# Reworked last step and tail: transpose order, part semaphore, accumulator evacuation on the Scalar engine, and per-half scaling

A Trainium2 kernel in raw Bass, reviewed for correctness before it was run.

## The reference

~~~python
import numpy as np
import jax
import jax.numpy as jnp
def _softmax(x, axis=-1):
    return jax.nn.softmax(x, axis=axis)
def _gelu(x):
    return jax.nn.gelu(x, approximate=True)
def _silu(x):
    return jax.nn.silu(x)
def _sigmoid(x):
    return jax.nn.sigmoid(x)
def _layernorm(x, axis=-1, eps=1e-05):
    m = jnp.mean(x, axis=axis, keepdims=True)
    v = jnp.var(x, axis=axis, keepdims=True)
    return (x - m) / jnp.sqrt(v + eps)
def _scatter_add(tgt, idx, src, axis=0):
    return tgt.at[idx].add(src)
def _segment_sum(src, seg, n):
    return jax.ops.segment_sum(src, seg, n)
kernel_name = 'mk_rec_standalone_d1_rec_r8_07ea0b'
def setup_inputs(seed: int=0):
    np.random.seed(seed)
    _w = jnp.asarray
    def _rec_inputs():
        import jax
        import jax.numpy as jnp
        _rk = jax.random.key(seed)
        r_inputs = jax.random.uniform(jax.random.fold_in(_rk, 1), (1024, 12500), jnp.float32, 0.0, 1)
        return r_inputs
    r_inputs = _rec_inputs()
    def _L0_rec_setup():
        import jax, jax.numpy as jnp
        import numpy as np
        BATCH = 256
        BUCKETS = 12500
        DIM = 64
        key = jax.random.key(seed)
        k1, k2 = jax.random.split(key)
        inputs = jax.random.uniform(k1, (BATCH, BUCKETS), dtype=jnp.float32)
        embeddings = jax.random.normal(k2, (BUCKETS, DIM), dtype=jnp.float32)
        return {'inputs': inputs, 'embeddings': embeddings}
    _L0_rec_all = _L0_rec_setup()
    _L0_rec_in = {k: v for k, v in _L0_rec_all.items() if k in ('embeddings',)}
    del _L0_rec_all
    return {'r_inputs': r_inputs, 'L0_rec_embeddings': _L0_rec_in['embeddings']}
def reference(r_inputs, L0_rec_embeddings):
    import jax
    import jax.numpy as jnp
    def _L0_rec_ref(inputs, embeddings):
        import jax, jax.numpy as jnp
        import numpy as np
        BATCH = 256
        BUCKETS = 12500
        DIM = 64
        out = jnp.matmul(inputs, embeddings)
        s = jnp.sum(inputs, axis=-1, keepdims=True)
        out = jnp.where(s > 0, out / s, jnp.zeros_like(out))
        return out
    y = _L0_rec_ref(r_inputs, L0_rec_embeddings)
    return y
_drawn_inputs = setup_inputs
def setup_inputs(seed=0):
    import zlib
    import numpy as np
    out = dict(_drawn_inputs(seed))
    spreads = {}
    factors = {}
    for name, (base, spread) in spreads.items():
        noise = np.random.default_rng([zlib.crc32(name.encode()), seed]).standard_normal(out[name].shape)
        drawn = base * np.exp(spread * noise) if base else spread * noise
        out[name] = jnp.asarray(drawn.astype(out[name].dtype))
    for name, factor in factors.items():
        out[name] = (out[name] * factor).astype(out[name].dtype)
    return out
~~~

## The kernel before

This version passed the check below.

~~~python
import concourse.bass as bass
from concourse import mybir
from contextlib import ExitStack
def rec_kernel(nc: bass.Bass, x: bass.AP, emb: bass.AP, out: bass.AP):
    fp32 = mybir.dt.float32
    bf16 = mybir.dt.bfloat16
    u32 = mybir.dt.uint32
    ALU = mybir.AluOpType
    ACT = mybir.ActivationFunctionType
    AX = mybir.AxisListType
    BATCH, BUCKETS = x.shape
    DIM = emb.shape[1]
    P = 128
    ROWS = 32
    QUARTERS = P // ROWS
    QCOLS = BUCKETS // QUARTERS
    PAIR = 2 * ROWS
    PAIRS = 7
    CHUNKS = 2 * PAIRS
    COLS = PAIRS * PAIR
    STEPS = -(-QCOLS // COLS)
    LAST = STEPS - 1
    LAST_COLS = QCOLS - LAST * COLS
    LAST_FULL = LAST_COLS // PAIR
    LAST_REST = LAST_COLS % PAIR
    TILES = 4
    GROUPS = BATCH // ROWS // TILES
    TROWS = GROUPS * ROWS
    ALONE = 4
    BLOCKS = BATCH // P
    LOOPED = 6
    PARTS = [(4, 7), (0, 2), (2, 4)]
    SLOTS = STEPS + 1
    assert LOOPED == LAST and LOOPED % 2 == 0 and QCOLS * QUARTERS == BUCKETS
    x_view = x.rearrange("(g r) (i k) -> i r g k", r=ROWS, i=QUARTERS)
    def emb_rows(i, start, pairs):
        a = i * QCOLS + start
        return emb[bass.ds(a, pairs * PAIR), :].rearrange("(q r t) d -> r q (t d)", r=ROWS, t=2)
    ctx = ExitStack()
    with ctx:
        def sb(name, shape, dt=fp32):
            return ctx.enter_context(nc.sbuf_tensor(name, shape, dt))
        def ps(name):
            return ctx.enter_context(nc.psum_tensor(name, [P, 512], fp32))
        def sem(name):
            return ctx.enter_context(nc.semaphore(name))
        x_all = sb("x_all", [P, TILES * GROUPS, COLS])
        xt = [x_all[:, GROUPS * k:GROUPS * (k + 1), :] for k in range(TILES)]
        tt = [sb(f"transposed{k}", [P, CHUNKS, TROWS]) for k in range(TILES)]
        et = [sb(f"emb{n}", [P, PAIRS, 2 * DIM]) for n in range(2)]
        e_last = sb("emb_last", [P, PAIRS, 2 * DIM])
        dump = sb("dump", [P, GROUPS, COLS], bf16)
        folded = sb("folded", [P, 2, GROUPS, 2 * PAIR])
        table_dump = sb("table_dump", [P, 1])
        partial = sb("partial_sums", [P, SLOTS, TILES * GROUPS])
        quarter_sums = sb("quarter_sums", [P, TILES * GROUPS])
        ident = sb("ident", [P, P])
        fold = sb("fold", [P, ROWS])
        zeros = sb("zeros", [P, TROWS], bf16)
        acc_sb = [sb(f"acc_sb{h}", [P, TROWS]) for h in range(2)]
        inverse = sb("inverse", [P, BLOCKS])
        positive = sb("positive", [P, BLOCKS], u32)
        scaled = sb("scaled", [P, BLOCKS, DIM])
        result = sb("result", [P, BLOCKS, DIM])
        acc = [ps(f"acc{h}") for h in range(2)]
        sum_ps = ps("sum_ps")
        flip = ps("flip")[:, :].rearrange("p (b d) -> p b d", d=DIM)
        x_landed = [[sem(f"x_landed{q}_{k}") for k in range(TILES)] for q in range(2)]
        part_landed = [[sem(f"part_landed{h}_{m}") for m in range(len(PARTS))] for h in range(2)]
        e_landed = [sem(f"e_landed{n}") for n in range(2)]
        e_last_landed = sem("e_last_landed")
        tile_transposed = sem("tile_transposed")
        tile_summed = sem("tile_summed")
        half_multiplied = [sem(f"half_multiplied{h}") for h in range(2)]
        zeros_ready = sem("zeros_ready")
        pads_ready = sem("pads_ready")
        pad_cleared = sem("pad_cleared")
        ident_zeroed = sem("ident_zeroed")
        ident_ready = sem("ident_ready")
        fold_ready = sem("fold_ready")
        quarters_ready = sem("quarters_ready")
        sums_folded = sem("sums_folded")
        scale_ready = sem("scale_ready")
        part_summed = sem("part_summed")
        fold_step = sem("fold_step")
        acc_copied = [sem(f"acc_copied{h}") for h in range(2)]
        flipped = sem("flipped")
        result_zeroed = sem("result_zeroed")
        scaled_ready = sem("scaled_ready")
        result_ready = sem("result_ready")
        stored = sem("stored")
        block = ctx.enter_context(nc.Block())
        LOWER, UPPER = (1, 0), (2, 3)
        def tile_landed(eng, k, done):
            eng.wait_ge(x_landed[0][k], done)
            eng.wait_ge(x_landed[1][k], done)
        def held(eng, value):
            return value if isinstance(value, int) else eng.snap(value)
        def load_x(eng, quarters, k, start, cols=COLS):
            for i in quarters:
                eng.dma_start(xt[k][ROWS * i:ROWS * (i + 1), :, 0:cols],
                              x_view[i, :, GROUPS * k:GROUPS * (k + 1), bass.ds(start, cols)]
                              ).then_inc(x_landed[quarters is UPPER][k], 16)
        def part_cols(m):
            q0, q1 = PARTS[m]
            return q0 * PAIR, min(q1 * PAIR, LAST_COLS)
        def load_part(eng, h, m):
            c0, c1 = part_cols(m)
            g = slice(2 * GROUPS * h, 2 * GROUPS * (h + 1))
            for i in (0, 2, 1, 3):
                eng.dma_start(x_all[ROWS * i:ROWS * (i + 1), g, c0:c1],
                              x_view[i, :, g, LAST * COLS + c0:LAST * COLS + c1]
                              ).then_inc(part_landed[h][m], 16)
        OTHERS = (part_cols(1)[0], part_cols(2)[1])
        WIDE = part_cols(1)[1]
        def load_e(eng, n, start):
            for i in reversed(range(QUARTERS)):
                eng.dma_start(et[n][ROWS * i:ROWS * (i + 1), :, :],
                              emb_rows(i, start, PAIRS)).then_inc(e_landed[n], 16)
        def load_e_last(eng):
            eng.wait_ge(pads_ready, 1)
            for i in range(QUARTERS):
                p = ROWS * i
                start = LAST * COLS
                eng.dma_start(e_last[p:p + ROWS, 0:LAST_FULL, :],
                              emb_rows(i, start, LAST_FULL)).then_inc(e_last_landed, 16)
                row = i * QCOLS + start + LAST_FULL * PAIR
                both = LAST_REST // 2
                eng.dma_start(e_last[p:p + both, LAST_FULL, :],
                              emb[row:row + 2 * both, :].rearrange("(r t) d -> r (t d)", t=2)
                              ).then_inc(e_last_landed, 16)
                if LAST_REST % 2:
                    eng.dma_start(e_last[p + both:p + both + 1, LAST_FULL, 0:DIM],
                                  emb[row + 2 * both:row + 2 * both + 1, :]).then_inc(e_last_landed, 16)
        def slot_free(eng, done):
            eng.wait_ge(tile_transposed, done)
            eng.wait_ge(tile_summed, done)
        def load_last_step(eng, parts):
            for h in range(2):
                slot_free(eng, 4 * (LAST - 1) + 2 * h + 2)
                for m in parts:
                    load_part(eng, h, m)
        E_LAST = 16 * QUARTERS * (2 + LAST_REST % 2)
        def store(eng, h):
            b = slice(BLOCKS // 2 * h, BLOCKS // 2 * (h + 1))
            eng.wait_ge(result_ready, h + 1)
            eng.dma_start(out.rearrange("(b p) d -> p b d", p=P)[:, b, :], result[:, b, :]).then_inc(stored, 16)
        @block.sync
        def _(sp):
            load_x(sp, LOWER, 0, 0)
            load_e(sp, 0, 0)
            for k in range(1, TILES):
                load_x(sp, LOWER, k, 0)
            load_e_last(sp)
            def next_step(s, n):
                start = held(sp, (s + 1) * COLS)
                e_free = held(sp, s + 1)
                for k in range(TILES):
                    slot_free(sp, held(sp, 4 * s + k + 1))
                    load_x(sp, LOWER, k, start)
                    if k == 1:
                        sp.wait_ge(half_multiplied[1], e_free)
                        load_e(sp, 1 - n, start)
            with sp.Fori(0, LOOPED // 2 - 1, 1) as two:
                for n in range(2):
                    next_step(two * 2 + n, n)
            next_step(LAST - 2, 0)
            load_last_step(sp, (0, 1))
            store(sp, 0)
            sp.wait_ge(stored, 32)
        @block.scalar
        def _(act):
            def sum_columns(k, slot, c0, c1):
                for n in range(GROUPS):
                    last = nc.scalar.activation(dump[:, n, 0:c1 - c0], xt[k][:, n, c0:c1], ACT.Copy,
                                                accum_out=partial[:, bass.ds(slot, 1), GROUPS * k + n])
                last.then_inc(tile_summed, 1)
            act.wait_ge(zeros_ready, 1)
            nc.scalar.activation(table_dump[:], zeros[:, 0:1], ACT.Copy)
            with act.Fori(0, LOOPED, 1) as s:
                landed = held(act, 32 * (s + 1))
                for k in range(TILES):
                    done = held(act, 4 * s + k + 1)
                    tile_landed(act, k, landed)
                    sum_columns(k, s, 0, COLS)
                    act.wait_ge(tile_summed, done)
            for h in range(2):
                act.wait_ge(part_landed[h][0], 64)
                for n, k in enumerate((2 * h, 2 * h + 1)):
                    sum_columns(k, LAST, *part_cols(0))
                    act.wait_ge(tile_summed, 4 * LAST + 3 * h + n + 1)
                act.wait_ge(part_landed[h][1], 64)
                act.wait_ge(part_landed[h][2], 64)
                sum_columns(2 * h, LAST + 1, *OTHERS)
                act.wait_ge(tile_summed, 4 * LAST + 3 * h + 3)
            act.wait_ge(half_multiplied[1], STEPS + 1)
            nc.scalar.copy(acc_sb[1][:], acc[1][:, 0:TROWS]).then_inc(acc_copied[1], 1)
            store(act, 1)
        @block.gpsimd
        def _(pool):
            nc.gpsimd.memset(e_last[:, LAST_FULL, :], 0.0).then_inc(pads_ready, 1)
            for k in range(TILES):
                load_x(pool, UPPER, k, 0)
            nc.gpsimd.memset(zeros[:], 0.0).then_inc(zeros_ready, 1)
            nc.gpsimd.memset(result[:], 0.0).then_inc(result_zeroed, 1)
            nc.gpsimd.memset(ident[:], 0.0).then_inc(ident_zeroed, 1)
            pool.wait_ge(ident_zeroed, 1)
            nc.gpsimd.affine_select(out=ident[:], in_=ident[:], compare_op=ALU.not_equal, fill=1.0, base=0,
                                    pattern=[[-1, P]], channel_multiplier=1).then_inc(ident_ready, 1)
            with pool.Fori(0, LOOPED - 1, 1) as s:
                start = held(pool, (s + 1) * COLS)
                for k in range(TILES):
                    slot_free(pool, held(pool, 4 * s + k + 1))
                    load_x(pool, UPPER, k, start)
            load_last_step(pool, (2,))
            for h in range(2):
                k = 2 * h + 1
                (a, _), (b, _) = part_cols(1), part_cols(2)
                pool.wait_ge(part_landed[h][1], 64)
                pool.wait_ge(part_landed[h][2], 64)
                nc.gpsimd.tensor_tensor(folded[:, h], xt[k][:, :, a:a + WIDE], xt[k][:, :, b:b + WIDE],
                                        ALU.add).then_inc(fold_step, 1)
                pool.wait_ge(fold_step, 2 * h + 1)
                nc.gpsimd.tensor_tensor(folded[:, h, :, 0:WIDE // 2], folded[:, h, :, 0:WIDE // 2],
                                        folded[:, h, :, WIDE // 2:WIDE], ALU.add).then_inc(fold_step, 1)
        @block.vector
        def _(dve):
            def transpose_tile(k):
                nc.vector.transpose(
                    tt[k][:].rearrange("p j (n c) -> p n j c", c=ROWS),
                    xt[k].rearrange("p n (q r t) -> p (n q) t r", t=2, r=ROWS)).then_inc(tile_transposed, 1)
            def clear_pad(k):
                nc.vector.memset(xt[k][:, :, LAST_COLS:COLS], 0.0).then_inc(pad_cleared, 1)
            dve.wait_ge(ident_ready, 1)
            nc.vector.tensor_reduce(fold[:], ident[:].rearrange("p (i r) -> p r i", r=ROWS),
                                    AX.X, ALU.add).then_inc(fold_ready, 1)
            with dve.Fori(0, LOOPED, 1) as s:
                landed = held(dve, 32 * (s + 1))
                free = held(dve, s + 1)
                for k in range(TILES):
                    tile_landed(dve, k, landed)
                    if k % 2 == 0:
                        dve.wait_ge(half_multiplied[k // 2], free)
                    transpose_tile(k)
            def transpose_part(h, m):
                q0, q1 = PARTS[m]
                dve.wait_ge(part_landed[h][m], 64)
                if m == 0:
                    for k in (2 * h, 2 * h + 1):
                        nc.vector.memset(xt[k][:, :, LAST_COLS:COLS], 0.0).then_inc(pad_cleared, 1)
                    dve.wait_ge(half_multiplied[h], STEPS)
                    dve.wait_ge(pad_cleared, 2 * h + 2)
                for k in (2 * h, 2 * h + 1):
                    for t in range(2):
                        last = nc.vector.transpose(
                            tt[k][:, 2 * q0 + t:2 * q1:2, :].rearrange("p q (n c) -> p n q c", c=ROWS),
                            xt[k][:, :, q0 * PAIR:q1 * PAIR].rearrange("p n (q r t) -> p t n q r",
                                                                       t=2, r=ROWS)[:, t])
                    last.then_inc(tile_transposed, 1)
            def over_block(t, b):
                return t[:, b].unsqueeze(2).broadcast_to((P, BLOCKS // 2, DIM))
            def sum_folded(h):
                k = 2 * h + 1
                dve.wait_ge(fold_step, 2 * h + 2)
                nc.vector.tensor_reduce(partial[:, LAST + 1, GROUPS * k:GROUPS * (k + 1)],
                                        folded[:, h, :, 0:WIDE // 2], AX.X, ALU.add).then_inc(part_summed, 1)
            for h in range(2):
                for m in range(len(PARTS)):
                    transpose_part(h, m)
            sum_folded(0)
            dve.wait_ge(half_multiplied[0], STEPS + 1)
            nc.vector.tensor_copy(acc_sb[0][:], acc[0][:, 0:TROWS]).then_inc(acc_copied[0], 1)
            sum_folded(1)
            dve.wait_ge(tile_summed, 4 * LAST + 6)
            dve.wait_ge(part_summed, 2)
            nc.vector.tensor_reduce(quarter_sums[:], partial[:].rearrange("p s g -> p g s"),
                                    AX.X, ALU.add).then_inc(quarters_ready, 1)
            dve.wait_ge(sums_folded, 1)
            nc.vector.reciprocal(inverse[:], sum_ps[:, 0:BLOCKS]).then_inc(scale_ready, 1)
            nc.vector.tensor_scalar(positive[:], sum_ps[:, 0:BLOCKS], 0.0, None, ALU.is_gt).then_inc(scale_ready, 1)
            dve.wait_ge(flipped, 1)
            dve.wait_ge(scale_ready, 2)
            halves = [slice(0, BLOCKS // 2), slice(BLOCKS // 2, BLOCKS)]
            for b in halves:
                nc.vector.tensor_tensor(scaled[:, b, :], flip[:, b, :], over_block(inverse, b),
                                        ALU.mult).then_inc(scaled_ready, 1)
            dve.wait_ge(result_zeroed, 1)
            for h, b in enumerate(halves):
                dve.wait_ge(scaled_ready, h + 1)
                nc.vector.copy_predicated(result[:, b, :], over_block(positive, b),
                                          scaled[:, b, :]).then_inc(result_ready, 1)
        @block.tensor
        def _(pe):
            def multiply(h, e, chunks=range(CHUNKS), tiles=(0, 1), final=False):
                for j in chunks:
                    for a in tiles:
                        mm = nc.tensor.matmul(acc[h][64 * a:64 * a + 64, 0:TROWS],
                                              e[:, j // 2, DIM * (j % 2):DIM * (j % 2 + 1)],
                                              tt[2 * h + a][:, j, :],
                                              start=False, stop=final and j == chunks[-1])
                return mm
            pe.wait_ge(zeros_ready, 1)
            for h in range(2):
                for a in range(2):
                    mm = nc.tensor.matmul(acc[h][64 * a:64 * a + 64, 0:TROWS], zeros[:, 0:DIM], zeros[:],
                                          start=True, stop=False)
                mm.then_inc(half_multiplied[h], 1)
            with pe.Fori(0, LOOPED // 2, 1) as two:
                for n in range(2):
                    pe.wait_ge(e_landed[n], 64 * two + 64)
                    for h in range(2):
                        pe.wait_ge(tile_transposed, 8 * two + (4 * n + 2 * h + 1))
                        multiply(h, et[n], range(ALONE), (0,))
                        pe.wait_ge(tile_transposed, 8 * two + (4 * n + 2 * h + 2))
                        multiply(h, et[n], range(ALONE, CHUNKS))
                        multiply(h, et[n], range(ALONE), (1,)).then_inc(half_multiplied[h], 1)
            def flip_half(h):
                pe.wait_ge(acc_copied[h], 1)
                for u in range(2):
                    mm = nc.tensor.transpose(flip[:, 4 * h + u:4 * h + 4:2, :],
                                             acc_sb[h][:, P * u:P * (u + 1)], ident[:])
                return mm
            pe.wait_ge(e_last_landed, E_LAST)
            pe.wait_ge(fold_ready, 1)
            for h in range(2):
                for m, (q0, q1) in enumerate(PARTS):
                    transposed = 4 * LAST + 6 * h + 2 * m
                    chunks = range(2 * q0, 2 * q1)
                    if m == 0:
                        pe.wait_ge(tile_transposed, transposed + 1)
                        multiply(h, e_last, chunks[:4], (0,))
                        pe.wait_ge(tile_transposed, transposed + 2)
                        multiply(h, e_last, chunks[4:])
                        multiply(h, e_last, chunks[:4], (1,))
                    else:
                        pe.wait_ge(tile_transposed, transposed + 2)
                        last = multiply(h, e_last, chunks, final=m == len(PARTS) - 1)
                last.then_inc(half_multiplied[h], 1)
            flip_half(0)
            pe.wait_ge(quarters_ready, 1)
            by_part = quarter_sums[:].rearrange("p (b w) -> p w b", w=4)
            for w in range(4):
                mm = nc.tensor.matmul(sum_ps[ROWS * w:ROWS * (w + 1), 0:BLOCKS], fold[:], by_part[:, w, :],
                                      start=True, stop=True)
            mm.then_inc(sums_folded, 1)
            flip_half(1).then_inc(flipped, 1)
_INS = ["r_inputs", "L0_rec_embeddings"]
_OUTS = [((1024, 64), "float32")]
def kernel(**inputs):
    import numpy as _np
    import concourse.bacc as _bacc
    from concourse import mybir as _mybir
    from concourse.bass_utils import run_bass_kernel_spmd as _run
    nc = _bacc.Bacc("TRN2", target_bir_lowering=False, num_devices=1)
    arrays, args = {}, []
    for name in _INS:
        a = _np.ascontiguousarray(inputs[name])
        arrays[f"in_{name}_dram"] = a
        args.append(nc.dram_tensor(f"in_{name}_dram", a.shape, _mybir.dt.from_np(a.dtype), kind="ExternalInput").ap())
    for i, (shape, dtype) in enumerate(_OUTS):
        dt = _mybir.dt.from_np(_np.dtype(dtype))
        args.append(nc.dram_tensor(f"out_{i}_dram", shape, dt, kind="ExternalOutput").ap())
    rec_kernel(nc, *args)
    r = _run(nc, [arrays], core_ids=[0])
    got = tuple(r.results[0][f"out_{i}_dram"] for i in range(len(_OUTS)))
    return got[0]
~~~

## The change

The change shortens the tail of the bucketed weighted-mean kernel. In the last step the Vector engine clears the padding before the part lands, and transposes even and odd chunks of both tiles in turn, so the Tensor engine can start after half of a part. The Scalar engine now evacuates both accumulators, which frees the Vector engine for the row sums. The flip back to row-major signals each half separately, so scaling of the first half can begin earlier.

~~~diff
--- before.py
+++ after.py
@@ -69,8 +69,9 @@
         part_landed = [[sem(f"part_landed{h}_{m}") for m in range(len(PARTS))] for h in range(2)]
         e_landed = [sem(f"e_landed{n}") for n in range(2)]
         e_last_landed = sem("e_last_landed")
         tile_transposed = sem("tile_transposed")
+        part_transposed = sem("part_transposed")
         tile_summed = sem("tile_summed")
         half_multiplied = [sem(f"half_multiplied{h}") for h in range(2)]
         zeros_ready = sem("zeros_ready")
         pads_ready = sem("pads_ready")
@@ -82,9 +83,9 @@
         sums_folded = sem("sums_folded")
         scale_ready = sem("scale_ready")
         part_summed = sem("part_summed")
         fold_step = sem("fold_step")
-        acc_copied = [sem(f"acc_copied{h}") for h in range(2)]
+        acc_copied = sem("acc_copied")
         flipped = sem("flipped")
         result_zeroed = sem("result_zeroed")
         scaled_ready = sem("scaled_ready")
         result_ready = sem("result_ready")
@@ -192,10 +193,11 @@
                 act.wait_ge(part_landed[h][1], 64)
                 act.wait_ge(part_landed[h][2], 64)
                 sum_columns(2 * h, LAST + 1, *OTHERS)
                 act.wait_ge(tile_summed, 4 * LAST + 3 * h + 3)
-            act.wait_ge(half_multiplied[1], STEPS + 1)
-            nc.scalar.copy(acc_sb[1][:], acc[1][:, 0:TROWS]).then_inc(acc_copied[1], 1)
+            for h in range(2):
+                act.wait_ge(half_multiplied[h], STEPS + 1)
+                nc.scalar.copy(acc_sb[h][:], acc[h][:, 0:TROWS]).then_inc(acc_copied, 1)
             store(act, 1)
         @block.gpsimd
         def _(pool):
             nc.gpsimd.memset(e_last[:, LAST_FULL, :], 0.0).then_inc(pads_ready, 1)
@@ -243,46 +245,44 @@
                         dve.wait_ge(half_multiplied[k // 2], free)
                     transpose_tile(k)
             def transpose_part(h, m):
                 q0, q1 = PARTS[m]
-                dve.wait_ge(part_landed[h][m], 64)
                 if m == 0:
+                    dve.wait_ge(tile_summed, 4 * (LAST - 1) + 2 * h + 2)
                     for k in (2 * h, 2 * h + 1):
                         nc.vector.memset(xt[k][:, :, LAST_COLS:COLS], 0.0).then_inc(pad_cleared, 1)
                     dve.wait_ge(half_multiplied[h], STEPS)
                     dve.wait_ge(pad_cleared, 2 * h + 2)
-                for k in (2 * h, 2 * h + 1):
-                    for t in range(2):
+                dve.wait_ge(part_landed[h][m], 64)
+                for t in range(2):
+                    for k in (2 * h, 2 * h + 1):
                         last = nc.vector.transpose(
                             tt[k][:, 2 * q0 + t:2 * q1:2, :].rearrange("p q (n c) -> p n q c", c=ROWS),
                             xt[k][:, :, q0 * PAIR:q1 * PAIR].rearrange("p n (q r t) -> p t n q r",
                                                                        t=2, r=ROWS)[:, t])
-                    last.then_inc(tile_transposed, 1)
-            def over_block(t, b):
-                return t[:, b].unsqueeze(2).broadcast_to((P, BLOCKS // 2, DIM))
+                    last.then_inc(part_transposed, 1)
             def sum_folded(h):
                 k = 2 * h + 1
                 dve.wait_ge(fold_step, 2 * h + 2)
                 nc.vector.tensor_reduce(partial[:, LAST + 1, GROUPS * k:GROUPS * (k + 1)],
                                         folded[:, h, :, 0:WIDE // 2], AX.X, ALU.add).then_inc(part_summed, 1)
+            def over_block(t, b):
+                return t[:, b].unsqueeze(2).broadcast_to((P, BLOCKS // 2, DIM))
             for h in range(2):
                 for m in range(len(PARTS)):
                     transpose_part(h, m)
-            sum_folded(0)
-            dve.wait_ge(half_multiplied[0], STEPS + 1)
-            nc.vector.tensor_copy(acc_sb[0][:], acc[0][:, 0:TROWS]).then_inc(acc_copied[0], 1)
-            sum_folded(1)
+                sum_folded(h)
             dve.wait_ge(tile_summed, 4 * LAST + 6)
             dve.wait_ge(part_summed, 2)
             nc.vector.tensor_reduce(quarter_sums[:], partial[:].rearrange("p s g -> p g s"),
                                     AX.X, ALU.add).then_inc(quarters_ready, 1)
             dve.wait_ge(sums_folded, 1)
             nc.vector.reciprocal(inverse[:], sum_ps[:, 0:BLOCKS]).then_inc(scale_ready, 1)
             nc.vector.tensor_scalar(positive[:], sum_ps[:, 0:BLOCKS], 0.0, None, ALU.is_gt).then_inc(scale_ready, 1)
-            dve.wait_ge(flipped, 1)
             dve.wait_ge(scale_ready, 2)
             halves = [slice(0, BLOCKS // 2), slice(BLOCKS // 2, BLOCKS)]
-            for b in halves:
+            for h, b in enumerate(halves):
+                dve.wait_ge(flipped, h + 1)
                 nc.vector.tensor_tensor(scaled[:, b, :], flip[:, b, :], over_block(inverse, b),
                                         ALU.mult).then_inc(scaled_ready, 1)
             dve.wait_ge(result_zeroed, 1)
             for h, b in enumerate(halves):
@@ -314,30 +314,23 @@
                         pe.wait_ge(tile_transposed, 8 * two + (4 * n + 2 * h + 2))
                         multiply(h, et[n], range(ALONE, CHUNKS))
                         multiply(h, et[n], range(ALONE), (1,)).then_inc(half_multiplied[h], 1)
             def flip_half(h):
-                pe.wait_ge(acc_copied[h], 1)
+                pe.wait_ge(acc_copied, h + 1)
                 for u in range(2):
                     mm = nc.tensor.transpose(flip[:, 4 * h + u:4 * h + 4:2, :],
                                              acc_sb[h][:, P * u:P * (u + 1)], ident[:])
                 return mm
             pe.wait_ge(e_last_landed, E_LAST)
             pe.wait_ge(fold_ready, 1)
             for h in range(2):
                 for m, (q0, q1) in enumerate(PARTS):
-                    transposed = 4 * LAST + 6 * h + 2 * m
-                    chunks = range(2 * q0, 2 * q1)
-                    if m == 0:
-                        pe.wait_ge(tile_transposed, transposed + 1)
-                        multiply(h, e_last, chunks[:4], (0,))
-                        pe.wait_ge(tile_transposed, transposed + 2)
-                        multiply(h, e_last, chunks[4:])
-                        multiply(h, e_last, chunks[:4], (1,))
-                    else:
-                        pe.wait_ge(tile_transposed, transposed + 2)
-                        last = multiply(h, e_last, chunks, final=m == len(PARTS) - 1)
+                    for t in range(2):
+                        pe.wait_ge(part_transposed, 2 * (len(PARTS) * h + m) + t + 1)
+                        last = multiply(h, e_last, range(2 * q0 + t, 2 * q1, 2),
+                                        final=m == len(PARTS) - 1 and t == 1)
                 last.then_inc(half_multiplied[h], 1)
-            flip_half(0)
+            flip_half(0).then_inc(flipped, 1)
             pe.wait_ge(quarters_ready, 1)
             by_part = quarter_sums[:].rearrange("p (b w) -> p w b", w=4)
             for w in range(4):
                 mm = nc.tensor.matmul(sum_ps[ROWS * w:ROWS * (w + 1), 0:BLOCKS], fold[:], by_part[:, w, :],
~~~

## The check

The check is the build for the chip, then a run in the instruction-level simulator with its race detector on. The run must end, and the outputs must be finite and agree with the reference within bounds. The ways it can end:

A. it passes
B. a data race: two accesses to the same memory (SBUF, PSUM or DRAM) that nothing orders, a PSUM bank conflict among them
C. a semaphore race: a wait that different increments can meet, or an increment or clear that is not ordered with a wait and can change what the wait sees
D. deadlock or hang: instructions wait on each other for ever, whether the build finds the cycle, the simulator stops, or the run times out
E. NaN or inf turns up in an output or on the way
F. wrong values: finite, but they differ from the reference by more than the check allows
G. a read of memory that was never written or still holds another tile's data, or an access out of bounds
H. the build refuses the kernel: no space, an operand or instruction that the hardware rules do not allow, or a check of the builder such as low-precision accumulation
I. the chip stops the program with an error

## The review, before the run

**Part semaphore.** `part_transposed` gets one increment per (h, m, t), attached after the `k` loop to the tile 2h+1 transpose. Vector is in order, so tile 2h is covered too. That makes 12 increments. The Tensor engine waits for `2 * (len(PARTS) * h + m) + t + 1`, which is 1 to 12 in the same order. `tile_transposed` now stops at 24, and the largest remaining wait on it is `slot_free(…, 24)`. Safe.

**Chunk indices.** The transpose writes `2 * q0 + t:2 * q1:2`, and the multiply reads `range(2 * q0 + t, 2 * q1, 2)`. Tensor may read even chunks while Vector writes odd ones, but the bytes are disjoint. The earlier version already overlapped strided, disjoint column ranges of `x_all`. `stop` falls on chunk 7, the last one issued. Safe.

**Reuse of `tt`.** `dve.wait_ge(half_multiplied[h], STEPS)` still precedes the first last-step write. Its value is 1 initial + 6 steps = 7. Safe.

**Early pad clear.** The memset writes columns 437:448, and part 0 loads 256:437, so the DMA may be in flight without overlap.
- Scalar's step-5 read is covered by `tile_summed` >= 22 + 2h, the count after tile 2h+1 of that step.
- The step-5 load was waited on by `tile_landed`.
- For h=0, Vector's own step-5 transpose of the same columns precedes the memset by program order only. This is write-after-read on one in-order engine, a small doubt.
- For h=1, `sum_folded(0)` waits on Pool. Pool had already passed `slot_free` 24, so the order is explicit.
- The transpose reads the pad after `pad_cleared` 2h+2.

**Accumulator copies.** `half_multiplied[h]` reaches 1+6+1 = 8 = STEPS+1 before Scalar reads `acc[h]`. Each accumulator has its own bank, so copying `acc[0]` during the second half's multiplies is clean. `acc_copied` has one producer, in order, and `flip_half` waits for h+1. Safe.

**Deadlock.** Scalar finishes all sums before the copies, and those sums need only landed parts. Pool's folds need part loads gated by step 5. Tensor needs `acc_copied` 1, then `quarters_ready`, then `acc_copied` 2. Vector needs `sums_folded`, then `flipped` 1 and 2. No cycle.

**The flip bank: least trust.** `flip` is a view of one `ps("flip")` tensor, `[P, 512]` fp32. That is 2 KiB per partition, exactly one bank. Half 0 is columns 0:256 and half 1 is columns 256:512, on all 128 partitions.

Before, `flipped` was raised once, after both halves, so Vector read only when Tensor had finished with the bank. Now `flip_half(0).then_inc(flipped, 1)` lets Vector run `tensor_tensor(scaled[:, b, :], flip[:, b, :], …)` on half 0 after `flipped` >= 1.

Tensor goes on to the four `sum_ps` matmuls, raises `sums_folded`, and enters `flip_half(1)`. Its only wait there is `acc_copied` >= 2, raised by Scalar. Nothing makes Tensor wait for `scaled_ready`, and Vector's first read does not wait for `flipped` 2.

`sums_folded` releases Vector just as Tensor moves on to the second pair of transposes. Vector runs a reciprocal and a compare on [128, 8], then reads `flip`. Those short instructions may delay the read but do not order it.

The bytes are disjoint, but the Trainium skill's "PSUM — Partial Sum Buffer" says two engines on the same bank and quadrant collide even at disjoint columns. A detector that treats a PSUM bank as the unit must report it. The repair is one bank per half, or a wait on `flipped` 2 before the first read.

**Numerics and layout.** The accumulation order changes slightly in fp32, which is harmless. Output indexing, `partial` slots and predicates are unchanged. All transposed columns are loaded or cleared.

Chances: A 18%, B 74%, C 2%, D 2%, E 0.5%, F 1%, G 1%, H 1%, I 0.5%.

Forecast: B

## The result

The version failed with a data race.

~~~text
RaceCondition: Single-core race (core 0)
WRITE(x_all) without proper synchronization with prior op READ(x_all) which is DVE instruction #22, but this WRITE is only synchronized with DVE instructions through #21.
Prior Instruction I-752 : DVE StreamTranspose wait:S[half_multiplied0]>=R[DVE_tmp_745] out=[dt.float32@transposed0_set:[[3584, 128], [32, 8], [256, 14], [1, 32]]] in=[dt.float32@x_all_set:[[14336, 128], [64, 56], [1, 2], [2, 32]]]  update:S[tile_transposed]++1
Current Instruction I-766 : DVE Memset wait:S[tile_summed]>=22 out=[dt.float32@x_all_set+437:[[14336, 128], [448, 8], [1, 11]]] mode=Const constant=0  update:S[pad_cleared]++1
~~~

## The repair

A later version passed the same check. Against the failing version:

~~~diff
--- before.py
+++ after.py
@@ -64,7 +64,7 @@
         result = sb("result", [P, BLOCKS, DIM])
         acc = [ps(f"acc{h}") for h in range(2)]
         sum_ps = ps("sum_ps")
-        flip = ps("flip")[:, :].rearrange("p (b d) -> p b d", d=DIM)
+        flip = [ps(f"flip{h}")[:, :].rearrange("p (b d) -> p b d", d=DIM)[:, 0:BLOCKS // 2] for h in range(2)]
         x_landed = [[sem(f"x_landed{q}_{k}") for k in range(TILES)] for q in range(2)]
         part_landed = [[sem(f"part_landed{h}_{m}") for m in range(len(PARTS))] for h in range(2)]
         e_landed = [sem(f"e_landed{n}") for n in range(2)]
@@ -247,7 +247,7 @@
             def transpose_part(h, m):
                 q0, q1 = PARTS[m]
                 if m == 0:
-                    dve.wait_ge(tile_summed, 4 * (LAST - 1) + 2 * h + 2)
+                    slot_free(dve, 4 * (LAST - 1) + 2 * h + 2)
                     for k in (2 * h, 2 * h + 1):
                         nc.vector.memset(xt[k][:, :, LAST_COLS:COLS], 0.0).then_inc(pad_cleared, 1)
                     dve.wait_ge(half_multiplied[h], STEPS)
@@ -282,7 +282,7 @@
             halves = [slice(0, BLOCKS // 2), slice(BLOCKS // 2, BLOCKS)]
             for h, b in enumerate(halves):
                 dve.wait_ge(flipped, h + 1)
-                nc.vector.tensor_tensor(scaled[:, b, :], flip[:, b, :], over_block(inverse, b),
+                nc.vector.tensor_tensor(scaled[:, b, :], flip[h], over_block(inverse, b),
                                         ALU.mult).then_inc(scaled_ready, 1)
             dve.wait_ge(result_zeroed, 1)
             for h, b in enumerate(halves):
@@ -317,7 +317,7 @@
             def flip_half(h):
                 pe.wait_ge(acc_copied, h + 1)
                 for u in range(2):
-                    mm = nc.tensor.transpose(flip[:, 4 * h + u:4 * h + 4:2, :],
+                    mm = nc.tensor.transpose(flip[h][:, u::2, :],
                                              acc_sb[h][:, P * u:P * (u + 1)], ident[:])
                 return mm
             pe.wait_ge(e_last_landed, E_LAST)
~~~

## Which parts matter

Each of these was run through the same check:

- only the part of the repair at lines 250 to 250 (from `dve.wait_ge(tile_summed, 4 * (LAST - 1) + 2 * h + 2)`) of the failing version: failed with a data race ("PsumBankConflict: PSUM bank conflict (core 0): DVE READ(flip) and the earlier PE WRITE(flip) both use PSUM bank 3, partitions 0-31, and nothing orders them: the earlier instruction is PE instruction #404 and engine DVE is only synchronized with PE instructions through #402. Two engines may not access one 2048-byte PSUM bank within the same 32-partition quadrant at the same time, reads included and whether or not their bytes overlap (here partitions 0-127 on PE and 0-127 on DVE): the bank is one single-ported RAM per partition and the hardware does not ar")
- only the part of the repair at lines 285 to 285 (from `nc.vector.tensor_tensor(scaled[:, b, :], flip[:, b, :], over_block(inv`) of the failing version: was refused by the build ("AssertionError: tensor_tensor partition size mismatch: AP[0] has 128 partitions, AP[1] has 8 partitions /   line 356, in kernel: rec_kernel(nc, *args) /   line 228, in rec_kernel: @block.vector")
- only the part of the repair at lines 320 to 320 (from `mm = nc.tensor.transpose(flip[:, 4 * h + u:4 * h + 4:2, :],`) of the failing version: was refused by the build ("IndexError: too many indices for AP: access pattern is 2-dimensional, but 3 were indexed /   line 356, in kernel: rec_kernel(nc, *args) /   line 292, in rec_kernel: @block.tensor")
- the repair without its part at lines 67 to 67 (from `flip = ps("flip")[:, :].rearrange("p (b d) -> p b d", d=DIM)`) of the failing version: was refused by the build ("AssertionError: tensor_tensor partition size mismatch: AP[0] has 128 partitions, AP[1] has 8 partitions /   line 356, in kernel: rec_kernel(nc, *args) /   line 228, in rec_kernel: @block.vector")
- the repair without its part at lines 250 to 250 (from `dve.wait_ge(tile_summed, 4 * (LAST - 1) + 2 * h + 2)`) of the failing version: failed with a data race, as before

## Why

**The failing line.** In `transpose_part`, for m == 0, the one wait ahead of the pad memset is now `dve.wait_ge(tile_summed, 4 * (LAST - 1) + 2 * h + 2)`. For h = 0 that is the `S[tile_summed]>=22` in the message. The wait orders Scalar's step-5 sums of tiles 0 and 1 before the memset. It says nothing about Vector's own step-5 transposes, which read the same pad columns 437:448.

**The counts.** Vector's first instruction is the `tensor_reduce` into `fold`, #1. Each of the six loop trips adds four transposes, so tile k of trip s is #(2 + 4s + k). Trip s = 5, k = 0 is #22, and it reads all of `xt[0]`. That is I-752, whose input starts at `x_all` offset 0. I-766 writes offset 437, 11 columns in each of 8 groups: the pad of `xt[0]`.

Vector's latest proof about itself is #21. The step-5 load of tile 3 was issued after `slot_free` 20, that is `tile_transposed` >= 20, and Vector waited for that load with `tile_landed`. Twenty transposes end at #21. Nothing tells Vector that #22 has finished. The detector does not accept Vector's program order as that proof, so it reports write-after-read.

**What the change removed.** Before, `dve.wait_ge(part_landed[h][m], 64)` stood ahead of the memset. Those loads were issued after `slot_free(eng, 4 * (LAST - 1) + 2 * h + 2)`, which waits for `tile_transposed` >= 22 as well as `tile_summed` >= 22. The order came through the DMA. Moving the wait below the memset dropped the `tile_transposed` half, and the new wait restored only the other half.

**The repair of this fault.** `slot_free(dve, 4 * (LAST - 1) + 2 * h + 2)` waits on both semaphores. `tile_transposed` >= 22 covers #22 and #23, the reads of tiles 0 and 1. This is a real wait on the reader's completion, not a way round the check. The repair without this line failed with a data race "as before".

**A second race behind it.** With only that line repaired, the run stops on a PSUM bank conflict over `flip`. The Tensor instructions count out:
- 4 zeroing matmuls, then 6 × 2 × 28 = 336 in the loop, reaching #340.
- 56 in the last step, reaching #396.
- `flip_half(0)` is #397–398, the sum matmuls #399–402, and `flip_half(1)` #403–404.

`sums_folded` carries Vector through #402. The read of half 0 waits only for `flipped` 1, so #404 is unordered with it. The second read waits for `flipped` 2 and is ordered.

The lines at 67, 285 and 320 cure this by giving each half its own PSUM tensor, one bank each. They belong together: the build refused 285 alone, 320 alone, and the repair without 67. No line of the repair is idle.

**Not settled.** Whether the h = 1 memset would have been reported in the failing version was not run. Its order there would come through `sum_folded(0)`, which waits on Pool after Pool's `slot_free` 24. Waiting for `flipped` 2 before the first read, in place of separate banks, was also not run.

## On a chip

For the reported race no harm is shown: three transposes, of tiles 1 to 3 in that trip, stand between the read and the memset in Vector's queue, and the stale data that the Trainium skill's "VectorE: DVE Perf Modes" measures between two Vector instructions is in read-after-write cases. The `flip` conflict is different: the skill's "PSUM — Partial Sum Buffer" says that two engines on one bank and quadrant at once raise a collision error and colliding reads mostly return wrong data. Whether the two accesses would coincide here depends on timing that no run shows.

## The review in hindsight

The letter is right, but the race reported first is not the one the review trusted least. The review did reach the memset and wrote that Vector's step-5 transpose "precedes the memset by program order only. This is write-after-read on one in-order engine, a small doubt." It then moved on without settling whether the detector accepts that order.

The code gave reason to check. Vector waits on its own semaphores elsewhere, though for read-after-write, with `pad_cleared` before the transposes and `scale_ready` before the multiply. The diff also showed the moved `part_landed` wait, which had carried `tile_transposed` >= 22 through the load. Asking what the removed wait proved, and comparing it with the new `tile_summed` wait, would have turned the doubt into the finding.

The `flip` bank analysis was correct. The run with only line 250 repaired reports the conflict, and its #402 and #404 match the review's point that `sums_folded` frees Vector just before `flip_half(1)`. The proposed cure, one bank per half, is the one the repair used.

## What to carry to other kernels

When a wait is moved or replaced, list everything it proved, including what it proved through the guard on the DMA it waited for, and check that the new wait proves each item. Here the detector wanted semaphore-carried order even between two Vector instructions, where the later one overwrites what the earlier one read. When a signal is split so that a consumer starts on half a PSUM tensor, check whether the producer still writes the same bank: disjoint columns of that bank do not prevent the conflict. One reported race can hide another, so carry on through the rest of the change.
